# A change to a kernel

A Trainium2 kernel in raw Bass. Each change is traced through the code before it is run; then its result is given, and at the end why.

## The inputs

From the reference program:

~~~python
kernel_name = 'mk_gps_d1_gnn_r32_48c606'
~~~

The reference program's inputs, by name, type and shape:

~~~text
x: float32 [3125, 256]
src: int32 [50000]
dst: int32 [50000]
L0_gnn_W: float32 [256, 256]
L0_gnn_b: float32 [256]
L0_gnn_a_src: float32 [1, 8, 32]
L0_gnn_a_trg: float32 [1, 8, 32]
L0_mix_w_qkv: float32 [768, 256, 5]
L0_mix_bn_gamma: float32 [768]
L0_mix_bn_beta: float32 [768]
L0_mix_w_dw: float32 [768, 1, 5]
L0_mix_w_pw: float32 [768, 32, 1]
L0_mix_w_res: float32 [256, 512, 1]
L0_mix_b_res: float32 [256]
L0_ffn_Wr: float32 [256, 8]
L0_ffn_br: float32 [8]
L0_ffn_W1: float32 [8, 256, 256]
L0_ffn_b1: float32 [8, 256]
L0_ffn_g1: float32 [8, 256]
L0_ffn_be1: float32 [8, 256]
L0_ffn_m1: float32 [8, 256]
L0_ffn_v1: float32 [8, 256]
L0_ffn_W2: float32 [8, 256, 256]
L0_ffn_b2: float32 [8, 256]
L0_ffn_g2: float32 [8, 256]
L0_ffn_be2: float32 [8, 256]
L0_ffn_m2: float32 [8, 256]
L0_ffn_v2: float32 [8, 256]
L0_ffn_Wo: float32 [8, 256, 256]
L0_ffn_bo: float32 [8, 256]
~~~

## The kernel

This version passes the check below. Parts that the changes do not touch are left out, as marked.

~~~python
import math
from contextlib import ExitStack
import numpy as np
import concourse.bass as bass
from concourse import mybir
F32 = mybir.dt.float32
F32R = mybir.dt.float32r
I32 = mybir.dt.int32
ALU = mybir.AluOpType
ACT = mybir.ActivationFunctionType
AX = mybir.AxisListType
P = 128
N = 3125
E = 50000
F = 256
KC = F // P
H = 8
DH = F // H
NT = -(-N // P)
LASTN = N - (NT - 1) * P
NPAD = NT * P
BLK = 512
NB = N // BLK
TPB = BLK // P
LASTB = N - NB * BLK
STEPS = NB + 1
STEP_TILES = [NT // STEPS + (i < NT % STEPS) for i in range(STEPS)]
HW = F + 2 * H
C2 = 768
MC = C2 // P
OC = 512
NX = 8
LN_EPS, BN_EPS, FBN_EPS, ATT_EPS, GAT_EPS = 1e-5, 1e-5, 1e-3, 1e-15, 1e-10
MIN_NORM = 1e-15
MAXNORM = float(np.float32(1.0 - 1e-5))
ATANH_MAX = math.atanh(MAXNORM)
SLOPE = 0.2
EC = 8
EG = EC * P
# ... lines 40 to 45 stand in the diff
GPT = 2
UNITS = 2
PASSES = (NT - 1) // UNITS
AHEAD = SLOTS - 1
XT = 8
PAIRS = [(t, min(2, NT - t)) for t in range(0, NT, 2)]
assert GPT * (NT - 1) == NG - 1 and PASSES * UNITS == NT - 1 and SLOTS == GPT * UNITS
CREDIT = 2
MM_CREDIT = 3
SPLIT = 2
def plus(a, b):
    if isinstance(b, int) and b == 0:
        return a
    if isinstance(a, int) and a == 0:
        return b
    return a + b
def cut(start, size):
    return slice(start, start + size) if isinstance(start, int) else bass.ds(start, size)
class Chain:
    def __init__(self, eng, sem):
        self.eng, self.sem, self.base, self.n = eng, sem, 0, 0
    def link(self, ins):
        ins.then_inc(self.sem, 1)
        self.n += 1
        self.eng.wait_ge(self.sem, plus(self.base, self.n))
    def enter(self):
        self.first = plus(self.base, self.n)
        return self.first
    def turn(self, i, per, start=0):
        self.base, self.n, self.per = plus(i * per, self.first - start * per), 0, per
    def leave(self, passes):
        assert self.n == self.per, (self.n, self.per)
        self.base, self.n = self.first + passes * self.per, 0
def first_tile_of(step):
    return sum(STEP_TILES[:step % STEPS])
def columns(step):
    left = N - first_tile_of(step) * P
    return min(STEP_TILES[step % STEPS] * P, left + left % 2)
def program(nc, a, out):
    with ExitStack() as ctx:
        def sb(name, shape, dt=F32):
            return ctx.enter_context(nc.sbuf_tensor(name, shape, dt))
        def sem(name):
            return ctx.enter_context(nc.semaphore(name))
        table = nc.dram_tensor("projected_rows", [NPAD, HW], F32, kind="Internal").ap()
        ranges = nc.dram_tensor("group_ranges", [2 * NG], I32, kind="Internal").ap()
        firsts = nc.dram_tensor("group_firsts", [2 * NG], I32, kind="Internal").ap()
        bank = [ctx.enter_context(nc.psum_tensor(f"bank{i}", [P, 512], F32)) for i in range(8)]
        b_q, b_k, b_v, b_o, b_r, b_hte = bank[:6]
        b_seg = bank[6:8]
        with ExitStack() as late:
            def late_sb(name, columns_, dt=F32R):
                return late.enter_context(nc.sbuf_tensor(name, [P, columns_], dt))
            late_sb("under_mixed", 2 * NPAD, F32)
            frh_all = late_sb("frh", KC * NPAD)
            frl_all = late_sb("frl", KC * NPAD)
            ew_all = late_sb("ew", (NT + 1) * ACOLS)
            g_late = [late_sb(f"g_late{i}", EC * HW) for i in range(SLOTS)]
        FRH, FRL = (b[:, :].rearrange("p (k n) -> p k n", k=KC) for b in (frh_all, frl_all))
        ew = ew_all[:, 0:4 * 3 * KC * F].rearrange("p (i h m k f) -> p i h m k f", i=2, h=2, m=3, k=KC)
        Z = sb("Z", [P, MC, NPAD])
        zflat = Z[:, :, :].rearrange("p c n -> p (c n)")
        x_in = zflat[:, 4 * NPAD:4 * NPAD + NT * F].rearrange("p (t f) -> p t f", f=F)
        mixed = Z[:, 0:2, :].rearrange("p c (t n) -> p t c n", n=P)
        frows = sb("frows", [P, (NT + 1) * ACOLS])
        FR = frows[:, 0:KC * NPAD].rearrange("p (k n) -> p k n", k=KC)
        ACC = frows[:, :].rearrange("p (t f) -> p t f", f=ACOLS)
        G = [sb(f"G{i}", [P, EC, HW]) for i in range(SLOTS)]
        hst = sb("hst", [P, NT + 1, 2 * H])
        tt_all = sb("TT", [P, 2 * MC * P])
# ... lines 116 to 128 left out
        early = [G[i][:, :, :].bitcast(I32).rearrange("p c n -> p (c n)") for i in range(SLOTS)]
        dst_rows = early[3][0:NG, 0:EG]
        dst_l = early[2][:, 0:NG * EC].rearrange("p (g c) -> p g c", c=EC)
        mod_l = early[2][:, NG * EC:2 * NG * EC].rearrange("p (g c) -> p g c", c=EC)
        src_l = sb("src_l", [P, NG, EC], I32)
        idx = [sb(f"idx{i}", [P, EC], I32) for i in range(SLOTS)]
        dst_f = sb("dst_f", [P, NG, EC])
        mod_f = sb("mod_f", [P, NG, EC])
        key = sb("key", [P, NG, EC])
# ... lines 138 to 148 left out
        xkey = sb("xkey", [P, EC])
        xtmp = sb("xtmp", [P, EC])
        dstb_all = sb("dstb", [P, 2 * EG], I32)
        dstb = [dstb_all[:, i * EG:(i + 1) * EG] for i in range(2)]
        hsel = [sb(f"hsel{i}", [P, H]) for i in range(2)]
        negt = [sb(f"negt{i}", [P, 1]) for i in range(2)]
        htmp = sb("htmp", [P, H])
        ohT = [sb(f"ohT{i}", [P, EG]) for i in range(2)]
        oh = [sb(f"oh{i}", [P, EC, P]) for i in range(2)]
# ... lines 158 to 162 left out
        zed = [sb(f"zed{i}", [P, EC, H]) for i in range(2)]
        mxe = sb("mxe", [P, EC, H])
        exs = sb("exs", [P, NT, H])
        mx2 = sb("mx2", [P, 4])
        mxr = sb("mxr", [2, 1])
        negc = sb("negc", [P, 1])
# ... lines 169 to 174 left out
        U = [sb(f"U{i}", [P, 3, 512]) for i in range(2)]
        bstats = U[0][:, 0, 0:MC * (NB + 1) * 6].rearrange("p (c b s) -> p c b s", c=MC, s=6)
        oT = sb("oT", [P, 512])
        junk = sb("junk", [P, 512])
        fvec = U[0][:, 0, 0:10 * KC * NX].rearrange("p (v e) -> p v e", v=10)
        ftmp = U[0][:, 0, 160:160 + 2 * KC * NX].rearrange("p (v e) -> p v e", v=2)
        faff = U[0][:, 0, 192:192 + 4 * KC * NX].rearrange("p (v e) -> p v e", v=4)
        gate = U[0][:, 1, 0:NT * NX].rearrange("p (t e) -> p t e", e=NX)
        spill = [junk[:, :].bitcast(mybir.dt.bfloat16)[:, i * 512:(i + 1) * 512] for i in range(2)]
        wT = junk[:, :].rearrange("p (c n) -> p c n", c=KC)
        bcolb = oT[:, 0:256].rearrange("p (c m) -> p c m", c=KC)
        wpw = oT[:, 256:256 + MC * 32].rearrange("p (c o) -> p c o", c=MC)
        ablk = sb("ablk", [P, KC, 2 * H])
        sq3 = [sb(f"sq3{i}", [P, 3]) for i in range(2)]
        tiny = sb("tiny", [P, 12])
        epsr = [sb(f"epsr{i}", [P, 2]) for i in range(2)]
        lneps = sb("lneps", [P, 1])
        ksum = sb("ksum", [P, 16])
        aff = [sb(f"aff{i}", [P, 4, KC]) for i in range(2)]
        wr = sb("wr", [P, KC, NX])
        brb = sb("brb", [P, NX])
        gred = sb("gred", [P, NT])
        gflat = [G[i][:, :, :].rearrange("p c n -> p (c n)") for i in range(SLOTS)]
        xr = [gflat[i][:, 0:F] for i in range(SLOTS)]
        hr = [gflat[i][:, F:2 * F] for i in range(SLOTS)]
        yr = [gflat[i][:, 2 * F:3 * F] for i in range(SLOTS)]
        xs2 = [gflat[i][:, 3 * F:4 * F] for i in range(SLOTS)]
        fs2 = [gflat[i][:, 4 * F:5 * F].rearrange("p (k n) -> p k n", k=KC) for i in range(SLOTS)]
        HB = KC * BLK
        hid = [oh[i][:, :, :].rearrange("p c w -> p (c w)").rearrange("p (k n) -> p k n", k=KC) for i in range(2)]
        hidh, hidl = ([[g_late[2 * m + i][:, j * HB:(j + 1) * HB].rearrange("p (k n) -> p k n", k=KC) for i in range(2)]
                       for m in range(2)] for j in range(2))
        raw = [b[:, 0:3 * KC * F].rearrange("p (m k f) -> p m k f", m=3, k=KC) for b in (tt_all, dstb_all.bitcast(F32))]
        bo4 = ohT[0][:, 0:TPB * F]
        gT = junk[:, 0:2 * P]
        names = ("rstd f0 inv_f0 n2 n t0 t1 t2 fsq no2 rs nf2 ff scale").split()
        nd = {k: nodes[:, i, :] for i, k in enumerate(names)}
        s = {}
        for names_ in (
            "x_pad x_in weights edge_fill edges",
            "idn consts",
            "vchain achain gchain diff",
            "rsq_in rsq_out ln_in ln_out",
            "wa_ready wa_mm wx_ready",
            "rng_ready rng_out rng_in",
            "xs_ready tr_done fs_ready fr_copied proj_mm hp_ready",
            "cm_in cm_tr cm_red cm_mm exs_in exs_out",
            "z_mm z_copied z_stats baff_ready",
            "tt_ready u_mm u_evac fsq_ready qk_ready eps_ready",
            "o_ready o_tr oT_ready r_mm mixed_ready no2_ready",
            "dstb_free hsel_tmp win_ready ohT_ready hte_ready",
            "z_done zl_ready exp_done msg_ready",
            "seg_ready acc_done g_free idx_ready",
            "xoT xhte xoh xseg",
            "mx_in mx_all",
            "ft_ready nf2_ready th_in th_out",
            "self_done weighed with_mix asm_done x2_ready",
            "xs2_ready tr2_done fs2_ready frh_ready frl_ready",
            "lg_mm lg_done sm_in sm_out gates gt_tr gt_ready",
            "bo_clear bo_in bo_mm x2b",
            "ffn_v faff_in faff_out w_hi w_lo",
            "h1_mm h1_r h1_hi h1_lo h2_mm h2_r h2_hi h2_lo",
            "y_mm y_add out_done",
        ):
            s.update({k: sem(k) for k in names_.split()})
        x_part = [sem(f"x_part{i}") for i in range((NT - 1) // XT)]
        gath = [sem(f"gath{i}") for i in range(SLOTS)]
        tout = [sem(f"tout{i}") for i in range(2)]
        h_back = [sem(f"h_back{i}") for i in range(SLOTS)]
# ... lines 244 to 249 stand in the diff
                yield j, slice(j * P, j * P + size), bank[4 + 2 * (step % 2) + j // 2][0:size, (j % 2) * F:(j % 2 + 1) * F]
        block = ctx.enter_context(nc.Block())
        @block.sync
        def _(sp):
            nc.sync.sem_inc(tout[0], 16)
            nc.sync.sem_inc(tout[1], 16)
            sp.wait_ge(s["x_pad"], 1)
            full = (NT - 1) * P
            for part, t in zip(x_part, range(0, NT - 1, XT)):
                sp.dma_start(x_in[:, t:t + XT, :], a["x"][t * P:(t + XT) * P, :].rearrange("(t p) f -> p t f", p=P)).then_inc(part, 16)
            sp.dma_start(x_in[0:LASTN, NT - 1, :], a["x"][full:N, :]).then_inc(s["x_in"], 16)
            for dst, src in (
                (wx[:, :, 0:F], a["W"].rearrange("(k p) n -> p k n", p=P)),
                (wT, a["WT"].rearrange("(c p) i -> p c i", p=P)),
                (acol[:, :], a["acol"]), (bcol[:, :], a["bcol"]),
                (hbias[:, 0:F], a["b"][None, :].broadcast_to([P, F])),
                (wqkv, a["wqkv"].rearrange("(k p) n -> p k n", p=P)),
                (wpw, a["wpw"]), (mixvec[:, :, :], a["mixvec"]),
                (wres[:, :, :], a["wres"].rearrange("(c p) n -> p c n", p=P)),
                (bres[:, :], a["b_res"][None, :].broadcast_to([P, F])),
            ):
                sp.dma_start(dst, src).then_inc(s["weights"], 16)
            sp.wait_ge(s["edge_fill"], 2)
            whole = (NG - 1) * EG
            sp.dma_start(dst_rows[0:NG - 1, :], a["dst"][0:whole].rearrange("(g e) -> g e", e=EG)).then_inc(s["edges"], 16)
            sp.dma_start(dst_rows[NG - 1:NG, 0:LASTE], a["dst"][whole:E][None, :]).then_inc(s["edges"], 16)
            sp.dma_start(dst_rows[NG - 1:NG, LASTE:EG], a["dst"][whole:whole + EG - LASTE][None, :]).then_inc(s["edges"], 16)
            rest, part = divmod(LASTE, P)
            for buf, lay, flat in ((src_l, "src_l", "src"), (dst_l, "dst_l", "dst")):
                sp.dma_start(buf[:, 0:NG - 1, :], a[lay]).then_inc(s["edges"], 16)
                sp.dma_start(buf[:, NG - 1, 0:rest], a[flat + "_t"]).then_inc(s["edges"], 16)
                sp.dma_start(buf[0:part, NG - 1, rest:rest + 1], a[flat][whole + rest * P:E][:, None]).then_inc(s["edges"], 16)
            sp.wait_ge(s["rng_ready"], 1)
            sp.dma_start(ranges.rearrange("(g c) -> g c", c=2), rng_i[:, 0:2]).then_inc(s["rng_out"], 16)
            for c in range(2):
                sp.dma_start(firsts[c * NG:(c + 1) * NG][:, None], rng_i[:, 2 + c:3 + c]).then_inc(s["rng_out"], 16)
            sp.wait_ge(s["rng_out"], 48)
            sp.dma_start(tab[:, :, :], ranges.rearrange("(a g c) -> a g c", a=1, c=2)).then_inc(s["rng_in"], 16)
            sp.dma_start(first_i, firsts[None, 0:NG].broadcast_to([P, NG])).then_inc(s["rng_in"], 16)
            sp.dma_start(firstm_i, firsts[None, NG:2 * NG].broadcast_to([P, NG])).then_inc(s["rng_in"], 16)
            def table_rows(t, slot):
                sp.wait_ge(s["hp_ready"], plus(t, 1 + CREDIT))
                sp.dma_start(table[cut(t * P, P), :], hp[slot][:, :]).then_inc(tout[slot], 16)
            with sp.Fori(0, NT // 2) as i:
                for j in range(2):
                    table_rows(plus(i * 2, j), j)
            table_rows(NT - 1, 0)
            def targets(g, slot, edges):
                sp.wait_ge(s["dstb_free"], plus(g, 1))
                sp.dma_start(dstb[slot][:, 0:edges], a["dst"][cut(g * EG, edges)][None, :].broadcast_to([P, edges])).then_inc(dstl[slot], 16)
            with sp.Fori(0, (NG - 1) // 2) as i:
                for j in range(2):
                    targets(i * 2 + j, j, EG)
            targets(NG - 1, 0, LASTE)
            sp.wait_ge(s["no2_ready"], CREDIT + NT)
            sp.wait_ge(s["o_tr"], CREDIT + NT)
            for dst, src in ((fvec[:, :, :], a["fvec"]), (wr[:, :, :], a["Wr"].rearrange("(k p) e -> p k e", p=P)),
                             (brb[:, :], a["br"][None, :].broadcast_to([P, NX]))):
                sp.dma_start(dst, src).then_inc(s["ffn_v"], 16)
            def rows_again(t, slot, rows):
                sp.wait_ge(s["self_done"], plus(t, 1))
                sp.dma_start(hr[slot], table[cut(t * P, P), 0:F]).then_inc(h_back[slot], 16)
            def x_again(t, slot, rows):
                sp.wait_ge(s["asm_done"], plus(t, 1))
                sp.dma_start(xr[slot][0:rows, :], a["x"][cut(t * P, rows), :]).then_inc(x_back[slot], 16)
            sp.wait_ge(s["g_free"], SLOTS + NG)
            for again in (rows_again, x_again):
                with sp.Fori(0, NT // SLOTS) as i:
                    for j in range(SLOTS):
# ... lines 319 to 338 left out
            for b in range(STEPS):
                sp.wait_ge(s["y_add"], full + b + 1 + CREDIT)
                for t in range(first_tile_of(b), first_tile_of(b) + STEP_TILES[b]):
                    rows = min(P, N - t * P)
                    sp.dma_start(out[t * P:t * P + rows, :].rearrange("n (c f) -> n c f", c=KC), mixed[0:rows, t]).then_inc(s["out_done"], 16)
            sp.wait_ge(s["out_done"], 16 * NT)
        @block.gpsimd
        def _(pool):
# ... lines 347 to 362 left out
            g.sem_inc(s["fr_copied"], CREDIT)
# ... lines 364 to 367 left out
            def sources(grp, slot, uses):
                if not isinstance(uses, int) or uses:
                    pool.wait_ge(gath[slot], uses)
                g.tensor_copy(idx[slot][:, :], src_l[:, cut(grp, 1), :].rearrange("p a c -> p (a c)")).then_inc(s["idx_ready"], 1)
            def gather(grp, slot, nxt):
                pool.wait_ge(s["idx_ready"], plus(grp, 1))
                pool.wait_ge(s["g_free"], plus(grp, 1))
                if nxt is not None:
                    sources(*nxt)
                for c in range(EC):
                    g.indirect_dma_start(
                        out=G[slot][:, c, :], out_offset=None, in_=table[:, :],
# ... lines 380 to 386 left out
            def with_next(grp, place, i, j):
                gather(grp, place % SLOTS, (plus(grp, 1), (place + 1) % SLOTS, plus(i * (16 * EC), (j + 1) // SLOTS * (16 * EC))))
# ... lines 389 to 399 left out
            def self_loop(t, slot, uses):
                pool.wait_ge(h_back[slot], uses)
                e = exs[:, cut(t, 1), :].rearrange("p a h -> p (a h)")
                g.tensor_tensor(yr[slot].rearrange("p (h d) -> p h d", h=H), hr[slot].rearrange("p (h d) -> p h d", h=H),
                                e[:, :, None].broadcast_to([P, H, DH]), ALU.mult).then_inc(s["gchain"], 1)
# ... lines 405 to 413 left out
        def _(act):
# ... lines 415 to 418 left out
            A.sem_inc(s["nf2_ready"], CREDIT)
            A.sem_inc(s["h1_hi"], 1)
            A.sem_inc(s["h2_hi"], 1)
            A.sem_inc(s["h1_r"], CREDIT)
            A.sem_inc(s["h2_r"], CREDIT)
            A.sem_inc(s["u_evac"], 3)
            A.sem_inc(s["no2_ready"], CREDIT)
            act.wait_ge(s["rsq_in"], 1)
            A.activation(nd["t0"], nd["t1"], ACT.Sqrt).then_inc(s["rsq_out"], 1)
            act.wait_ge(s["rsq_in"], 2)
            A.activation(nd["n"], nd["n2"], ACT.Sqrt).then_inc(s["rsq_out"], 1)
            act.wait_ge(s["ln_in"], 1)
            A.activation(nd["t1"], nd["t0"], ACT.Ln).then_inc(s["ln_out"], 1)
            act.wait_ge(s["wa_mm"], 1)
            A.copy(wx[:, :, F:HW], b_r[:, 0:KC * 2 * H].rearrange("p (k h) -> p k h", k=KC)).then_inc(s["wx_ready"], 1)
            A.copy(hbias[:, F:HW], b_r[:, 64:64 + 2 * H]).then_inc(s["wx_ready"], 1)
            def features(t, slot):
                act.wait_ge(s["tr_done"], plus(t, 1 + CREDIT))
                act.wait_ge(s["proj_mm"], plus(t, 1))
                act.wait_ge(s["fr_copied"], plus(t, 1))
                A.copy(fs[slot][:, :, :], bank[slot][:, 0:F].rearrange("p (k n) -> p k n", k=KC)).then_inc(s["fs_ready"], 1)
            with act.Fori(0, NT // 2) as i:
                for j in range(2):
                    features(plus(i * 2, j), j)
            features(NT - 1, 0)
            act.wait_ge(s["exs_in"], 1)
            A.activation(exs[:, :, :], exs[:, :, :], ACT.Exp, bias=negc[:, 0:1]).then_inc(s["exs_out"], 1)
            def z_copy(b, n):
                for c in range(MC):
                    act.wait_ge(s["z_mm"], plus(b * MC, c + 1))
                    A.copy(Z[:, c, cut(b * BLK, n)], bank[c % 3][:, 0:n]).then_inc(s["z_copied"], 1)
            with act.Fori(0, NB) as b:
                z_copy(b, BLK)
            z_copy(NB, P)
            act.wait_ge(s["rsq_in"], 3)
            A.activation(baff[:, 0, :], baff[:, 1, :], ACT.Sqrt).then_inc(s["rsq_out"], 1)
            act.wait_ge(s["baff_ready"], 1)
            def batch_norm(t, slot, free):
                if free is not None:
                    act.wait_ge(s["u_mm"], free)
                for c in range(MC):
                    ins = A.activation(TT[slot][:, c, :], Z[:, c, cut(t * P, P)], ACT.Relu,
                                       bias=baff[:, 1, c:c + 1], scale=baff[:, 0, c:c + 1])
                ins.then_inc(s["tt_ready"], 1)
            def squares(t, slot):
                act.wait_ge(s["o_tr"], plus(t, 1))
                act.wait_ge(s["no2_ready"], plus(t, 1))
                for m in range(3):
                    act.wait_ge(s["u_mm"], plus(t * 3, m + 2))
                    act.wait_ge(s["u_evac"], plus(t * 3, m + 2))
                    A.activation(U[slot][:, m, :], bank[m][:, :], ACT.Copy if m == 2 else ACT.Relu)
                    A.activation(spill[(slot * 3 + m) % 2], bank[m][:, :], ACT.Square, accum_out=sq3[slot][:, m:m + 1]).then_inc(s["u_evac"], 1)
            def epsilon(t, slot):
                act.wait_ge(s["fsq_ready"], plus(t, 1))
                A.activation(epsr[slot][:, 0:1], nd["fsq"][:, cut(t, 1)], ACT.Ln).then_inc(s["achain"], 1)
                act.wait_ge(s["achain"], plus(t * 2, 1))
                A.activation(epsr[slot][:, 1:2], epsr[slot][:, 0:1], ACT.Exp, scale=0.5, bias=lneps[:, 0:1]).then_inc(s["achain"], 1)
                act.wait_ge(s["achain"], plus(t * 2, 2))
                act.wait_ge(s["qk_ready"], plus(t, 1))
                A.activation(U[slot][:, 1, :], U[slot][:, 2, :], ACT.Identity, bias=epsr[slot][:, 1:2]).then_inc(s["eps_ready"], 1)
            def out_features(t, slot):
                act.wait_ge(s["o_ready"], plus(t, 1))
                A.activation(U[slot][:, 1, :], U[slot][:, 0, :], ACT.Square, accum_out=nd["no2"][:, cut(t, 1)]).then_inc(s["no2_ready"], 1)
                act.wait_ge(s["o_tr"], plus(t, 1 + CREDIT))
                act.wait_ge(s["r_mm"], plus(t, 1))
                A.copy(oT[:, :], b_o[:, :]).then_inc(s["oT_ready"], 1)
            def mixed_out(t):
                act.wait_ge(s["r_mm"], plus(t, 2))
                A.copy(mixed[:, cut(t, 1)].rearrange("p a c n -> p (a c) n"),
# ... lines 488 to 494 stand in the diff
                A.activation(ohT[par][:, 0:edges], dstb[par][:, 0:edges], ACT.Abs, bias=negt[par][:, 0:1]).then_inc(s["diff"], 1)
                act.wait_ge(s["diff"], plus(g, 1))
                A.activation(ohT[par][:, 0:edges], ohT[par][:, 0:edges], ACT.Relu, scale=-1.0, bias=1.0).then_inc(s["ohT_ready"], 1)
            def unit(i, v, before=2, groups=GPT, last=False):
                t = plus(i * UNITS, v)
                g = t * GPT
                def next_targets(k):
                    final = isinstance(i, int) and i == PASSES - 1 and v == UNITS - 1
                    if final and k == 1:
                        return
                    targets(plus(g, k + 2), k, plus(i * 32, (GPT * v + k + 2) // 2 * 16 + 16), LASTE if final else EG)
                if groups:
                    if not last:
                        next_targets(0)
                        exponentials(plus(g, 1), (GPT * v + 1) % SLOTS, 1)
                if before >= 1:
                    epsilon(plus(t, -1), 1 - v)
                if groups:
                    squares(t, v)
                if groups and not last:
                    next_targets(1)
                    exponentials(plus(g, 2), (GPT * v + 2) % SLOTS, 0)
                    batch_norm(plus(t, 1), 1 - v, plus(t * 3, 1) if not isinstance(t, int) or t else None)
                if before >= 1:
                    out_features(plus(t, -1), 1 - v)
                if before >= 2:
                    mixed_out(plus(t, -2))
            act.preload_act_table_set("natural_log_exp_and_others")
            targets(0, 0, 16, EG)
            targets(1, 1, 16, EG)
            batch_norm(0, 0, None)
            exponentials(0, 0, 0)
            for v in range(UNITS):
                unit(0, v, before=v)
            with act.Fori(1, PASSES - 1) as i:
                for v in range(UNITS):
                    unit(i, v)
            for v in range(UNITS):
                unit(PASSES - 1, v)
            unit(PASSES, 0, last=True)
            unit(PASSES, 1, groups=0)
            mixed_out(NT - 1)
            act.wait_ge(s["rsq_in"], 4)
            A.activation(nd["t1"], nd["t0"], ACT.Sqrt).then_inc(s["rsq_out"], 1)
            def norms(t, j):
                act.wait_ge(s["ft_ready"], plus(t, 1))
                act.wait_ge(s["nf2_ready"], plus(t, 1))
                A.activation(junk[:, j * F:(j + 1) * F].rearrange("p (c n) -> p c n", c=KC), mixed[:, cut(t, 1)].rearrange("p a c n -> p (a c) n"),
                             ACT.Square, accum_out=nd["nf2"][:, cut(t, 1)]).then_inc(s["nf2_ready"], 1)
            with act.Fori(0, NT // TPB) as i:
                for j in range(TPB):
                    norms(plus(i * TPB, j), j % 2)
            norms(NT - 1, 0)
            act.wait_ge(s["th_in"], 1)
            A.activation(nd["n"], nd["t0"], ACT.Sqrt).then_inc(s["achain"], 1)
            act.wait_ge(s["achain"], 2 * NT + 1)
            A.activation(nd["t1"], nd["n"], ACT.Tanh).then_inc(s["th_out"], 1)
            act.wait_ge(s["faff_in"], 1)
            A.activation(ftmp[:, :, :], ftmp[:, :, :], ACT.Sqrt).then_inc(s["faff_out"], 1)
            act.wait_ge(s["rsq_in"], 5)
            A.activation(nd["t0"], nd["t1"], ACT.Sqrt).then_inc(s["rsq_out"], 1)
            def features2(t, slot):
                act.wait_ge(s["tr2_done"], plus(t, 1 + SLOTS))
                act.wait_ge(s["lg_mm"], plus(t, 1))
                act.wait_ge(s["frl_ready"], plus(t, 1))
                src = bank[slot][:, 0:F].rearrange("p (k n) -> p k n", k=KC)
                A.copy(fs2[slot][:, :, :], src).then_inc(s["fs2_ready"], 1)
                A.copy(FRH[:, :, cut(t * P, P)], src).then_inc(s["frh_ready"], 1)
            with act.Fori(0, NT // SLOTS) as i:
# ... lines 564 to 567 left out
            A.activation(gate[:, :, :], gate[:, :, :], ACT.Exp).then_inc(s["sm_out"], 1)
# ... lines 569 to 576 left out
            def hidden(n, s_, layer):
                cols, par = columns(s_), s_ % 2
                mm, done, hi, lo = (s[f"h{layer + 1}_{x}"] for x in ("mm", "r", "hi", "lo"))
                for m in range(KC):
# ... lines 581 to 585 left out
                    A.activation(hid[layer][:, m, 0:cols], bank[2 * layer + m][:, 0:cols], ACT.Relu, bias=norm[:, 2 * layer + 1, m:m + 1],
# ... lines 587 to 591 left out
                act.wait_ge(done, plus(n * KC, KC + CREDIT))
                A.copy(hidh[layer][par][:, :, 0:cols], hid[layer][:, :, 0:cols]).then_inc(hi, 1)
            def step(i, s_):
                if not (isinstance(i, int) and s_ >= 2 * STEPS - 1):
# ... lines 596 to 602 left out
            def steps(i, last):
                for s_ in range(1, 2 * STEPS + (not last)):
                    if s_ == SPLIT:
                        split_weights(plus(i * 2, 1), 1, plus(i * 48, 48), plus(i * (2 * STEPS), CREDIT))
                    if s_ == SPLIT + STEPS and not last:
                        split_weights(plus(i * 2, 2), 0, plus(i * 48, 96), plus(i * (2 * STEPS), STEPS + CREDIT))
# ... lines 609 to 613 left out
        def _(pe):
            T = nc.tensor
            T.sem_inc(s["tr_done"], CREDIT)
# ... lines 617 to 619 left out
            T.sem_inc(s["proj_mm"], CREDIT)
            T.sem_inc(s["o_tr"], CREDIT)
            T.sem_inc(s["tr2_done"], SLOTS)
            T.sem_inc(s["lg_mm"], SLOTS)
            T.sem_inc(s["y_mm"], CREDIT)
# ... lines 625 to 627 left out
            for k in range(KC):
                for c in range(KC):
                    T.matmul(b_r[:, k * 2 * H:(k + 1) * 2 * H], wT[:, c, k * P:(k + 1) * P], ablk[:, c, :], start=(c == 0), stop=(c == KC - 1))
            for c in range(KC):
                ins = T.matmul(b_r[:, 64:64 + 2 * H], bcolb[:, c, :], ablk[:, c, :], start=(c == 0), stop=(c == KC - 1))
            ins.then_inc(s["wa_mm"], 1)
            pe.wait_ge(s["idn"], 1)
            def turn(t, slot):
                pe.wait_ge(s["xs_ready"], plus(t, 1))
                if not (isinstance(t, int) and t < 2):
# ... lines 638 to 662 left out
            pe.wait_ge(s["fr_copied"], NT + CREDIT)
            pe.wait_ge(s["hp_ready"], CREDIT + NT)
# ... lines 665 to 700 left out
            def per_edge(par, first_col):
                for c in range(EC):
                    ins = T.matmul(b_hte[:, first_col + c * H:first_col + (c + 1) * H], ohT[par][:, c * P:(c + 1) * P], hsel[par][:, :],
                                   start=True, stop=True)
                return ins
            def targets(g, par):
                pe.wait_ge(s["ohT_ready"], plus(g, 1))
                if not (isinstance(g, int) and g == 0):
                    pe.wait_ge(s["zl_ready"], g)
                per_edge(par, 0).then_inc(s["hte_ready"], 1)
            def sums_of(slot, par):
                for c in range(EC):
                    ins = T.matmul(b_seg[par][:, 0:ACOLS], oh[par][:, c, :], G[slot][:, c, 0:ACOLS], start=(c == 0), stop=(c == EC - 1))
# ... lines 714 to 730 left out
            def step(g, k, first=False, left=3):
# ... lines 732 to 738 left out
                pe.wait_ge(s["msg_ready"], plus(g, 1))
                pe.wait_ge(s["acc_done"], plus(g, 1))
                sums_of(k % SLOTS, par).then_inc(s["seg_ready"], 1)
            def unit(t, v, before=2, lefts=(3, 3)):
# ... lines 743 to 745 left out
                if lefts:
                    u_rows(t, v)
                    step(g, GPT * v, first=isinstance(t, int) and t == 0, left=lefts[0])
# ... lines 749 to 766 left out
            def turn2(t, slot):
                pe.wait_ge(s["xs2_ready"], plus(t, 1))
                if not (isinstance(t, int) and t < SLOTS):
# ... lines 770 to 796 left out
            for n, (t, tiles) in enumerate(PAIRS):
                row = t * NX % P // 32 * 32
                rows = min(32, NT * NX - t // TPB * 32)
# ... lines 800 to 802 left out
                T.matmul(bank[4 + n % 4][:, 0:tiles * F], gT[row:row + rows, t * NX // P * P:(t * NX // P + 1) * P],
                         bo4[row:row + rows, c:c + tiles * F], start=True, stop=True).then_inc(s["bo_mm"], 1)
# ... lines 805 to 860 left out
        def _(dve):
# ... lines 862 to 864 left out
            V.sem_inc(s["g_free"], SLOTS)
            V.sem_inc(s["hp_ready"], CREDIT)
            V.sem_inc(s["y_add"], CREDIT)
# ... lines 868 to 871 left out
            V.sem_inc(s["acc_done"], CREDIT)
# ... lines 873 to 934 left out
            per_chunk = P // DH
            for c in range(KC):
                for q in range(per_chunk):
                    h = c * per_chunk + q
                    rows = slice(q * DH, (q + 1) * DH)
                    ins = V.tensor_copy(ablk[rows, c, h:h + H + 1:H], acol[rows, c:c + 3:2])
# ... lines 941 to 944 left out
            for q in range(P // 32):
                rows = slice(q * 32, (q + 1) * 32)
                V.tensor_tensor(ip[rows, 1:MC + 1, q * 32:(q + 1) * 32], wpw[rows],
                                mixvec[rows, 2, :][:, :, None].broadcast_to([32, MC, 32]), ALU.mult)
# ... lines 949 to 970 left out
            def project(t, slot, use):
                dve.wait_ge(s["proj_mm"], plus(t, 1 + CREDIT))
# ... lines 973 to 988 left out
            dve.wait_ge(s["hp_ready"], CREDIT + NT)
            V.tensor_reduce(mx2[:, 0:1], hst[:, 0:NT, 0:H], AX.XY, ALU.max)
            link(V.tensor_reduce(mx2[:, 2:3], hst[:, 0:NT, H:2 * H], AX.XY, ALU.max))
# ... lines 992 to 997 left out
            link(V.tensor_scalar(negc[:, :], tiny[:, 1:2], -1.0, None, ALU.mult))
# ... lines 999 to 1006 left out
            link(V.tensor_tensor(dst_f[:, :, :], dst_f[:, :, :], first_f[:, :, None].broadcast_to([P, NG, EC]), ALU.subtract))
            link(V.tensor_scalar(mod_f[:, :, :], mod_f[:, :, :], 1.0, None, ALU.add))
            window_key(key[:, :, :], dst_f[:, :, :], mod_f[:, :, :], link)
            link(V.tensor_tensor(exs[:, :, :], hst[:, 0:NT, 0:H], hst[:, 0:NT, H:2 * H], ALU.add))
            V.scalar_tensor_tensor(out=exs[:, :, :], in0=exs[:, :, :], scalar=SLOPE, in1=exs[:, :, :], op0=ALU.mult, op1=ALU.max).then_inc(s["exs_in"], 1)
            link(V.memset(mxe[:, :, :], 0.0))
# ... lines 1013 to 1030 left out
            def factors(t, slot):
                u = U[slot]
                dve.wait_ge(s["u_evac"], plus(t * 3, 3 + 3))
                link(V.tensor_reduce(tiny[:, 0:1], sq3[slot][:, :], AX.X, ALU.add))
                V.tensor_scalar(nd["fsq"][:, cut(t, 1)], tiny[:, 0:1], A2, None, ALU.max).then_inc(s["fsq_ready"], 1)
                k3 = u[:, 1, :].rearrange("p (g d) -> p g d", d=32)
                q3 = u[:, 0, :].rearrange("p (g d) -> p g d", d=32)
                link(V.tensor_reduce(ksum[:, :], k3, AX.X, ALU.add))
                V.tensor_tensor(q3, q3, ksum[:, :, None].broadcast_to([P, 16, 32]), ALU.mult).then_inc(s["qk_ready"], 1)
            def outputs(t, slot):
                u = U[slot]
                dve.wait_ge(s["eps_ready"], plus(t, 1))
                link(V.reciprocal(u[:, 1, :], u[:, 1, :]))
                link(V.tensor_tensor(u[:, 1, :], u[:, 1, :], u[:, 2, :], ALU.mult))
                V.tensor_tensor(u[:, 0, :], u[:, 0, :], u[:, 1, :], ALU.mult).then_inc(s["o_ready"], 1)
            turns_a = dve.alloc_register("dve_extra_a")
            turns_b = dve.alloc_register("dve_extra_b")
            dve.reg_mov(turns_a, 0)
            dve.reg_mov(turns_b, 0)
            def first_tile(g):
                return dve.value_load(tab[0:1, cut(g, 1), 0], min_val=0, max_val=NT - 1)
            def later_windows(g):
                return dve.value_load(tab[0:1, cut(g, 1), 1], min_val=0, max_val=NPAD // P)
            def column(buf, g):
                return buf[:, cut(g, 1)]
            def drained(ins):
                dve.drain()
            def h_trg_of_window(g, par, tile, order):
                order(V.tensor_scalar(htmp[:, :], hst[:, bass.ds(tile + 1, 1), H:2 * H].rearrange("p a h -> p (a h)"), column(below, g), None, ALU.mult))
                return V.scalar_tensor_tensor(out=hsel[par][:, :], in0=hst[:, bass.ds(tile, 1), H:2 * H].rearrange("p a h -> p (a h)"),
                                              scalar=column(above, g), in1=htmp[:, :], op0=ALU.mult, op1=ALU.add)
            def window(g, par):
                tile = first_tile(g)
                if not (isinstance(g, int) and g == 0):
                    dve.wait_ge(s["win_ready"], g)
                V.tensor_scalar(htmp[:, :], hst[:, bass.ds(tile + 1, 1), H:2 * H].rearrange("p a h -> p (a h)"), column(below, g), None,
                                ALU.mult).then_inc(s["hsel_tmp"], 1)
                V.tensor_scalar(negt[par][:, :], column(target, g), -1.0, None, ALU.mult)
                dve.wait_ge(s["hsel_tmp"], plus(g, 1))
                V.scalar_tensor_tensor(out=hsel[par][:, :], in0=hst[:, bass.ds(tile, 1), H:2 * H].rearrange("p a h -> p (a h)"),
                                       scalar=column(above, g), in1=htmp[:, :], op0=ALU.mult, op1=ALU.add).then_inc(s["win_ready"], 1)
            def scores(g, slot, par, uses, here=None):
                z = zed[par][:, :, :]
                dve.wait_ge(gath[slot], uses)
                dve.wait_ge(s["hte_ready"], plus(g, 1))
                V.tensor_tensor(z, G[slot][:, :, F:F + H], b_hte[:, 0:EC * H].rearrange("p (c h) -> p c h", c=EC), ALU.add).then_inc(s["z_done"], 1)
                if here is not None:
                    onehot(oh[1 - par][:, :, :], of_group(key, here))
                more = later_windows(g)
                with dve.If(more > 0):
                    V.memset(dcur[:, 0:1], 0.0)
                    with dve.Fori(1, more + 1) as w:
                        done = dve.snap(turns_a)
                        tile = nc.s_assert_within(dve.snap(first_tile(g) + w), 0, NT - 1,
                                                  skip_runtime_bounds_check_because="a group's last window starts at or before its last target")
                        dve.drain()
                        V.tensor_scalar(dcur[:, 0:1], dcur[:, 0:1], float(P), None, ALU.add)
                        dve.drain()
                        V.tensor_tensor(dcur[:, 1:2], column(target, g), dcur[:, 0:1], ALU.add)
                        dve.drain()
                        V.tensor_scalar(ohT[par][:, :], dstb[par][:, :], dcur[:, 1:2], None, ALU.is_equal)
                        h_trg_of_window(g, par, tile, drained).then_inc(s["xoT"], 1)
                        dve.wait_ge(s["xhte"], done + 1)
                        V.tensor_tensor(z, z, b_hte[:, 256:256 + EC * H].rearrange("p (c h) -> p c h", c=EC), ALU.add)
                        dve.drain()
                        dve.reg_add(turns_a, turns_a, 1)
                dve.wait_ge(s["z_done"], plus(g, 1))
                V.scalar_tensor_tensor(out=z, in0=z, scalar=SLOPE, in1=z, op0=ALU.mult, op1=ALU.max).then_inc(s["zl_ready"], 1)
                V.sem_inc(s["dstb_free"], 1)
            def onehot(out_, keys):
                return V.tensor_tensor(out_, keys[:, :, None].broadcast_to([P, EC, P]), row_f[:, None, :].broadcast_to([P, EC, P]), ALU.is_equal)
            def of_group(buf, g):
                return buf[:, cut(g, 1), :].rearrange("p a c -> p (a c)")
# ... lines 1104 to 1112 stand in the diff
                    ins = V.scalar_tensor_tensor(out=rows, in0=b_seg[par][:, 0:ACOLS], scalar=column(mask, g), in1=rows, op0=ALU.mult, op1=ALU.add)
                return ins
            def collect(g, slot, par):
                tile, more = first_tile(g), later_windows(g)
                dve.wait_ge(s["acc_done"], plus(g, CREDIT))
                dve.wait_ge(s["seg_ready"], plus(g, 2))
                accumulate(g, par, tile).then_inc(s["acc_done"], 1)
                with dve.If(more > 0):
                    V.memset(dcur[:, 0:1], 0.0)
                    with dve.Fori(1, more + 1) as w:
                        done = dve.snap(turns_b)
                        later = nc.s_assert_within(dve.snap(tile + w), 0, NT - 1,
                                                   skip_runtime_bounds_check_because="a group's last window starts at or before its last target")
                        dve.drain()
                        V.tensor_scalar(dcur[:, 0:1], dcur[:, 0:1], float(P), None, ALU.add)
                        dve.drain()
                        V.tensor_scalar(xtmp[:, :], of_group(dst_f, g), dcur[:, 0:1], None, ALU.subtract)
                        dve.drain()
                        window_key(xkey[:, :], xtmp[:, :], of_group(mod_f, g), drained)
                        onehot(oh[par][:, :, :], xkey).then_inc(s["xoh"], 1)
                        dve.wait_ge(s["xseg"], done + 1)
                        accumulate(g, par, later)
                        dve.drain()
                        dve.reg_add(turns_b, turns_b, 1)
                V.sem_inc(s["g_free"], 1)
            rest, part = divmod(LASTE, P)
            def step(g, i, k, first=False, left=3):
                par = k % 2
                if left >= 2:
                    window(plus(g, 2), par)
                if left >= 1:
                    scores(plus(g, 1), (k + 1) % SLOTS, 1 - par, plus(i * (16 * EC), (k + 1) // SLOTS * (16 * EC) + 16 * EC), here=g)
                else:
                    onehot(oh[par][:, :, :], of_group(key, g))
                messages(g, k % SLOTS, par, [(P, slice(0, EC))] if left else [(P, slice(0, rest)), (part, slice(rest, rest + 1))])
                if not first:
                    collect(plus(g, -1), (k - 1) % SLOTS, 1 - par)
            def unit(i, v, before=2, lefts=(3, 3)):
                t = plus(i * UNITS, v)
                g = plus(i * SLOTS, GPT * v)
                first = isinstance(t, int) and t == 0
                step(g, i, GPT * v, first=first, left=lefts[0])
                if before >= 1:
                    outputs(plus(t, -1), 1 - v)
                if len(lefts) > 1:
                    step(plus(g, 1), i, GPT * v + 1, left=lefts[1])
                factors(t, v)
            window(0, 0)
            window(1, 1)
            scores(0, 0, 0, 16 * EC)
            dve.wait_ge(s["z_mm"], (NB + 1) * MC)
            link(V.memset(ACC[:, :, :], 0.0))
            for v in range(UNITS):
                unit(0, v, before=v)
            ch.enter()
            with dve.Fori(1, PASSES - 1) as i:
                ch.turn(i, 4 * UNITS, 1)
                for v in range(UNITS):
                    unit(i, v)
            ch.leave(PASSES - 2)
            for v in range(UNITS):
                unit(PASSES - 1, v, lefts=(3, 3) if v + 1 < UNITS else (2, 1))
            unit(PASSES, 0, lefts=(0,))
            collect(NG - 1, (NG - 1) % SLOTS, 0)
            outputs(NT - 1, 0)
            dve.wait_ge(s["exs_out"], 1)
            dve.drain()
            V.tensor_reduce(tiny[:, 0:1], mxe[:, :, :], AX.XY, ALU.max)
            V.tensor_reduce(tiny[:, 1:2], exs[:, 0:NT - 1, :], AX.XY, ALU.max)
            link(V.memset(tiny[:, 2:3], 0.0))
# ... lines 1183 to 1186 left out
            dve.wait_ge(s["no2_ready"], CREDIT + NT)
# ... lines 1188 to 1202 left out
            dve.wait_ge(s["nf2_ready"], CREDIT + NT)
# ... lines 1204 to 1226 left out
            def attention(t):
                dve.wait_ge(s["self_done"], plus(t, 1 + SLOTS))
                y = ACC[:, cut(t, 1), 0:F].rearrange("p a (h d) -> p (a h) d", h=H)
                w = winv[:, cut(t, 1), :].rearrange("p a h -> p (a h)")
                V.tensor_tensor(y, y, w[:, :, None].broadcast_to([P, H, DH]), ALU.mult).then_inc(s["weighed"], 1)
# ... lines 1232 to 1244 left out
            def assemble(i, j):
                t = plus(i * SLOTS, j)
                known = isinstance(t, int)
# ... lines 1248 to 1270 left out
            def rest_rows(t, slot):
                dve.wait_ge(s["frh_ready"], plus(t, 1))
                rows = cut(t * P, P)
                V.tensor_tensor(FRL[:, :, rows], fs2[slot][:, :, :], FRH[:, :, rows].bitcast(F32), ALU.subtract).then_inc(s["frl_ready"], 1)
# ... lines 1275 to 1290 left out
            g3 = gred[:, :, None].broadcast_to([P, NT, NX])
# ... lines 1292 to 1310 left out
            def add_outputs(n, s_, e):
                dve.wait_ge(s["y_mm"], plus(n, 1 + CREDIT))
                dve.wait_ge(s["y_add"], plus(n, CREDIT))
                for j, nodes_, y in outputs_of(s_):
                    t = first_tile_of(s_) + j
                    rows = nodes_.stop - nodes_.start
                    m = mixed[0:rows, t]
                    ins = V.scalar_tensor_tensor(out=m, in0=y.rearrange("p (c n) -> p c n", c=KC), scalar=gate[0:rows, t, cut(e, 1)], in1=m,
# ... lines 1319 to 1340 left out
def _layout(i):
# ... lines 1342 to 1351 left out
    arrays = {
        **tail,
        "x": g("x"), "src": g("src"), "dst": g("dst"),
        "src_l": g("src")[:whole].reshape(NG - 1, EC, P).transpose(2, 0, 1),
        "dst_l": g("dst")[:whole].reshape(NG - 1, EC, P).transpose(2, 0, 1),
# ... lines 1357 to 1378 left out
~~~

## The check

Each version is built for the chip and then run in the instruction-level simulator with its race detector on. The run must end, and the outputs must be finite and agree with the reference within bounds. A version can fail by a data race, a semaphore race, a deadlock, NaN or inf, wrong values, a read of memory that it has not written, or a refusal by the build. The simulator fills memory that was never written with NaN and refuses most reads of bytes that still belong to an earlier tile.

## Change 1, to the kernel above

~~~diff
--- before.py
+++ after.py
@@ -40,6 +40,7 @@
 NG = -(-E // EG)
 LASTE = E - (NG - 1) * EG
 ACOLS = F + H
+EXPS = 320
 TSHIFT = P.bit_length() - 1
 PAD_DST = -1000000
 SLOTS = 4
@@ -244,6 +245,8 @@
         x_back = [sem(f"x_back{i}") for i in range(SLOTS)]
         w_raw = [sem(f"w_raw{i}") for i in range(2)]
         dstl = [sem(f"dstl{i}") for i in range(2)]
+        def exps(par):
+            return b_seg[par][:, EXPS:EXPS + EC * H].rearrange("p (c h) -> p c h", c=EC)
         def outputs_of(step):
             for j in range(-(-columns(step) // P)):
                 size = min(P, columns(step) - j * P)
@@ -488,7 +491,10 @@
                        b_r[:, 0:F].rearrange("p (c n) -> p c n", c=KC)).then_inc(s["mixed_ready"], 1)
             def exponentials(g, slot, par):
                 act.wait_ge(s["zl_ready"], plus(g, 1))
-                A.activation(G[slot][:, :, F:F + H], zed[par][:, :, :], ACT.Exp, bias=negc[:, 0:1]).then_inc(s["exp_done"], 1)
+                A.activation(G[slot][:, :, F:F + H], zed[par][:, :, :], ACT.Exp, bias=negc[:, 0:1])
+                if not (isinstance(g, int) and g < 2):
+                    act.wait_ge(s["g_free"], plus(g, SLOTS - 1))
+                A.activation(exps(par), zed[par][:, :, :], ACT.Exp, bias=negc[:, 0:1]).then_inc(s["exp_done"], 1)
             def targets(g, par, uses, edges):
                 act.wait_ge(dstl[par], uses)
                 act.wait_ge(s["win_ready"], plus(g, 1))
@@ -1104,9 +1110,9 @@
             def messages(g, slot, par, parts):
                 dve.wait_ge(s["exp_done"], plus(g, 1))
                 for rows, cs in parts:
-                    V.tensor_tensor(mxe[0:rows, cs, :], mxe[0:rows, cs, :], G[slot][0:rows, cs, F:F + H], ALU.max)
+                    V.tensor_tensor(mxe[0:rows, cs, :], mxe[0:rows, cs, :], exps(par)[0:rows, cs, :], ALU.max)
                 m3 = G[slot][:, :, 0:F].rearrange("p c (h d) -> p c h d", h=H)
-                V.tensor_tensor(m3, m3, G[slot][:, :, F:F + H][:, :, :, None].broadcast_to([P, EC, H, DH]), ALU.mult).then_inc(s["msg_ready"], 1)
+                V.tensor_tensor(m3, m3, exps(par)[:, :, :, None].broadcast_to([P, EC, H, DH]), ALU.mult).then_inc(s["msg_ready"], 1)
             def accumulate(g, par, tile):
                 for part, mask in ((tile, above), (tile + 1, below)):
                     rows = ACC[:, bass.ds(part, 1), :].rearrange("p a f -> p (a f)")
~~~

### Trace

1. The hunks, in order.
- `EXPS = 320`: a column offset.
- `exps(par)`: fp32 view `b_seg[par][:, 320:384]`, shape [128, 8, 8], in bank 6 (par 0) or bank 7 (par 1).
- `exponentials`: the Exp into `G[slot][:, :, F:F + H]` loses its increment. A wait on `g_free` is added for g ≥ 2. A second Exp writes `exps(par)` and carries `exp_done`.
- `messages`: both VectorE instructions read `exps(par)` in place of the G columns 256..263.

2. Bounds and legality. `EC * H` = 64, so columns 320..383 lie inside 512. `ACOLS` = 264, so `sums_of` writes columns 0..263, disjoint from them. The ScalarE write to PSUM is fp32, a 4-byte dtype. Each VectorE instruction has exactly one PSUM tensor input, and its other input and output are in SBUF. For g = 48, `LASTE` = 50000 − 49152 = 848, `rest` = 6 and `part` = 80; `exps(par)[0:80, 6:7, :]` starts at partition 0. All of these operands are legal.

3. First writer. `exponentials(g)` writes all 64 columns of `exps(g % 2)`. `messages(g)` reads them after `exp_done` ≥ g+1, which the new Exp raises. `sums_of(g)` has `start=(c == 0)`. The Trainium skill, PSUM — Partial Sum Buffer, says that this clears written-bits and leaves the data. That matmul follows `msg_ready` ≥ g+1 in any case, so the exponentials are consumed before it.

4. What does the new wait mean? `g_free` starts at `SLOTS` = 4, and `collect(j)` adds 1, giving 5+j. The wait is for g+3, so j = g−2. For g=2 it needs 5, which is `collect(0)`. For g=25 it needs 28, `collect(23)`. For g=48 it needs 51, `collect(46)`. Group g−2 is the previous user of the same bank.

5. Deadlock? In VectorE order, `step(k)` holds `scores(k+1)`, `messages(k)`, `collect(k−1)`. `exponentials(g)` needs `collect(g−2)`, which sits in `step(g−1)` behind `messages(g−1)`, and that needs only `exponentials(g−1)`. `collect(g−2)` also needs `seg_ready`, hence `sums_of(g−2)`, which needs `msg_ready` ≥ g−1 and `acc_done` ≥ g−1 (`collect(g−4)`). ScalarE work behind the stalled wait is `epsilon`, `squares` or `batch_norm`. `outputs(t−1)` needs `epsilon(t−1)`, and it comes after `step(2t)`, which contains the `collect(2t−1)` that `exponentials(2t+1)` waits for. `u_rows(t)` precedes `step(2t)` on TensorE and needs `batch_norm(t)`, issued after `exponentials(2t)`, which waits for `collect(2t−2)` and so for `sums_of(2t−2)` in the earlier unit. The rest of the TensorE unit is in lines left out. The printed lines form no cycle.

6. Does the wait order the Exp after `accumulate(g−2)` has finished reading the bank? `collect` runs `accumulate(g, par, tile).then_inc(s["acc_done"], 1)`, then `with dve.If(more > 0)`, then `V.sem_inc(s["g_free"], 1)`. That last increment stands alone and is attached to no engine instruction. When `more` = 0, no `dve.drain()` and no wait on `acc_done` lies between the two `scalar_tensor_tensor` reads of `b_seg[par][:, 0:ACOLS]` and the increment. The same PSUM page warns that a sequencer instruction waits only for earlier instructions to be dispatched, so an increment there is no completion signal. The wait `acc_done` ≥ g+2 at the head of `collect(g)` covers the collects through `collect(g−1)`, not the reads of `collect(g)` itself. ScalarE never waits on `acc_done` in the printed lines. Its other wait, `zl_ready` ≥ g+1, comes from `scores(g)`, which is issued before `collect(g−2)`. For g=2, the ScalarE write to bank 6, columns 320..383, is therefore unordered against the VectorE reads of bank 6, columns 0..263, on all four quadrants. That page counts two engines in one bank and quadrant as a collision even at disjoint columns. The suspicion stands whenever a group has no later window; `more` is data-dependent. When `more` > 0 the drains in the loop close it.

7. TensorE against the new Exp. `sums_of(g−2)` completed before `seg_ready`, which `collect(g−2)` waited on ahead of its `g_free` increment, so that pair is ordered. `sums_of(g)` follows `msg_ready`, and hence `exp_done`. `messages(g−2)` completed before `sums_of(g−2)`, which closes the overwrite of the old exponentials.

8. The Exp into G, now without an increment. Its only printed reader is `sums_of(g)`, through `G[slot][:, c, 0:ACOLS]`. The chain is: second Exp, `exp_done`, `messages`, `msg_ready`, matmul. The PSUM page calls the ScalarE queue strict FIFO, and the signalling Exp comes later in that queue. No instruction on ScalarE reads the first Exp's output. The values equal those in PSUM, since both use the same `zed[par]` and `negc`.

9. `zed[par]` is rewritten by `scores(g+2)` in `step(g+1)`, after `messages(g)` waited for `exp_done` ≥ g+1. The second read of `zed` is covered by that wait.

10. Weighing. Operands, values, counts and printed wait cycles close. The one open fault is step 6: the `g_free` wait shows only that `accumulate(g−2)` was issued, not that it completed. The ScalarE write and the VectorE read can thus meet in one bank, earliest at g=2 in bank 6. The overlap is at bank level, not byte level, which leaves some chance that it goes unreported. The forecast is a data race in the form of a PSUM bank conflict.

Verdict before the run: it fails with a data race (chance of passing: 30 in 100).

### Result

The version failed with a data race.

~~~text
PsumBankConflict: PSUM bank conflict (core 0): Activation WRITE(bank6) and the earlier DVE READ(bank6) both use PSUM bank 6, partitions 0-31, and nothing orders them: the earlier instruction is DVE instruction #272 and engine Activation is only synchronized with DVE instructions through #268.
Prior Instruction I-6815 : DVE TensorScalarPtr out=[dt.float32@frows_set:R[DVE_tmp_6813][[6864, 128], [1, 264]]] in=[dt.float32@bank6_set:[[512, 128], [1, 264]], dt.float32@below_set:[[49, 128], [1, 1]], dt.float32@frows_set:R[DVE_tmp_6813][[6864, 128], [1, 264]]] op0=AluOpType.mult reverse0=False op1=AluOpType.add reverse1=False apply_transpose=False is_tensor_scalar_addr=False is_scalar_tensor_tensor=True is_tensor_tensor_scan=False negate_second_output=False  update:S[acc_done]++1
Current Instruction I-1082 : ACT Activation wait:S[g_free]>=5 out=[dt.float32@bank6_set+320:[[512, 128], [1, 64]]] in=[dt.float32@zed0_set:[[64, 128], [1, 64]], dt.float32@negc_set:[[1, 128], [1, 1]], 1, 0] func=ActivationFunctionType.Exp  update:S[exp_done]++1
~~~

## Trying a fix

Step 6 found this: Activation I-1082, past `g_free` >= 5, meets DVE read #272 of `accumulate(0)` in bank 6, while Activation is only synchronized with DVE through #268. `acc_done`, raised by #272 itself, supplies completion; `g_free` must stay for later windows.

~~~diff
--- before.py
+++ after.py
@@ -494,4 +494,5 @@
                 A.activation(G[slot][:, :, F:F + H], zed[par][:, :, :], ACT.Exp, bias=negc[:, 0:1])
                 if not (isinstance(g, int) and g < 2):
+                    act.wait_ge(s["acc_done"], plus(g, 1))
                     act.wait_ge(s["g_free"], plus(g, SLOTS - 1))
                 A.activation(exps(par), zed[par][:, :, :], ACT.Exp, bias=negc[:, 0:1]).then_inc(s["exp_done"], 1)
~~~

`acc_done` starts at `CREDIT` = 2, so `collect(g-2)` raises it to g+1: 3 at g=2, 49 at g=48. That increment sits on the second read and precedes `g_free`, so no new cycle arises. Each `collect` waits for the earlier increments, so the count is unambiguous. Reads of later windows are drained before `g_free`. The remaining risk is a later bank conflict or a wait cycle through left-out TensorE lines, which is small. Chance of passing: 86 in 100.

The patched version passed the check.

The run confirms that the race of step 6 is gone and that no deadlock follows in the simulator; the patched version was not run on a chip. The patch cures the fault and keeps every line of the change. That `g_free` must stay rests on the code's later-window reads, since no run dropped it. A `dve.drain()` before the `g_free` increment in `collect` would be another place, untested.

## Why change 1 failed

The rule is in the Trainium skill, PSUM — Partial Sum Buffer: two engines in one bank and quadrant collide even at disjoint columns, and a sequencer-side increment by itself signals dispatch only. Before the change ScalarE wrote these exponentials to SBUF alone, and TensorE waits on `acc_done` before `sums_of`.

On a chip, that page reports an error status and mostly wrong data for the colliding read (not run here).

The trace in hindsight. The forecast was right, and step 6 decided it. The doubt in step 10, that a bank-level overlap might go unreported, is settled: the checker reports it at disjoint columns. The data-dependent `more` of step 6 is likely 0 for group 0, since a drain would have ordered the reported read. Step 5's list of ScalarE work behind the stalled wait is incomplete: `unit` also issues `next_targets`, `out_features` and `mixed_out` there. Step 5 rested partly on left-out TensorE lines, as did the `seg_ready` count in step 7; the patched version keeps the `g_free` wait and ends, which settles the deadlock doubt in the simulator. The trace named no second fault, and the run showed none.

To carry over. When a change puts one engine's read or write into a PSUM bank and quadrant that another engine uses, even at other columns, check that its wait rests on the completion of the other engine's last use there: an increment attached by `then_inc` to that use or to a later compute instruction in that engine's queue, or one that follows a drain or a wait that covers the use. A standalone `sem_inc` that some branch reaches without a drain or a wait that covers the earlier instruction shows there only that this instruction was issued.
